# Sparse-expert kernel: ordering of the packed expert weights, the tile-load schedule around the loop's drain steps, and the storage of normalised activations per chunk

A Trainium2 kernel in raw Bass, reviewed for correctness before it was run.

## The reference

~~~python
import numpy as np
import jax
import jax.numpy as jnp
def _softmax(x, axis=-1):
    return jax.nn.softmax(x, axis=axis)
def _gelu(x):
    return jax.nn.gelu(x, approximate=True)
def _silu(x):
    return jax.nn.silu(x)
def _sigmoid(x):
    return jax.nn.sigmoid(x)
def _layernorm(x, axis=-1, eps=1e-05):
    m = jnp.mean(x, axis=axis, keepdims=True)
    v = jnp.var(x, axis=axis, keepdims=True)
    return (x - m) / jnp.sqrt(v + eps)
def _scatter_add(tgt, idx, src, axis=0):
    return tgt.at[idx].add(src)
def _segment_sum(src, seg, n):
    return jax.ops.segment_sum(src, seg, n)
kernel_name = 'mk_prb_d2_jaxref_r4_8b3d3a'
def setup_inputs(seed: int=0):
    np.random.seed(seed)
    _w = jnp.asarray
    def _L0_attn_setup():
        import jax, jax.numpy as jnp
        import numpy as np
        D_MODEL = 256
        N_HEADS = 16
        D_HEAD = D_MODEL // N_HEADS
        BLOCK = 128
        B, T = (2, 512)
        def _flash_attention(Q, K, V, block_size, scale):
            Bb, H, Tt, d = Q.shape
            n_blocks = Tt // block_size
            Kb = K.reshape(Bb, H, n_blocks, block_size, d).transpose(2, 0, 1, 3, 4)
            Vb = V.reshape(Bb, H, n_blocks, block_size, d).transpose(2, 0, 1, 3, 4)
            starts = jnp.arange(n_blocks) * block_size
            q_pos = jnp.arange(Tt)
            def step(carry, xs):
                m, l, acc = carry
                kb, vb, st = xs
                scores = scale * jnp.einsum('bhtd,bhsd->bhts', Q, kb)
                kv_pos = st + jnp.arange(block_size)
                future = kv_pos[None, :] > q_pos[:, None]
                scores = jnp.where(future[None, None], -jnp.inf, scores)
                m_new = jnp.maximum(m, jnp.max(scores, axis=-1, keepdims=True))
                p = jnp.exp(scores - m_new)
                corr = jnp.exp(m - m_new)
                l = corr * l + jnp.sum(p, axis=-1, keepdims=True)
                acc = corr * acc + jnp.einsum('bhts,bhsd->bhtd', p, vb)
                return ((m_new, l, acc), None)
            m0 = jnp.full((Bb, H, Tt, 1), -jnp.inf, dtype=jnp.float32)
            l0 = jnp.zeros((Bb, H, Tt, 1), dtype=jnp.float32)
            a0 = jnp.zeros((Bb, H, Tt, d), dtype=jnp.float32)
            (m, l, acc), _ = jax.lax.scan(step, (m0, l0, a0), (Kb, Vb, starts))
            return acc / jnp.maximum(l, 1e-12)
        key = jax.random.key(seed)
        ks = jax.random.split(key, 5)
        x = jax.random.normal(ks[0], (B, T, D_MODEL), dtype=jnp.float32)
        def init_w(k):
            return jax.random.normal(k, (D_MODEL, D_MODEL), dtype=jnp.float32) / np.sqrt(D_MODEL).astype(np.float32)
        return {'x': x, 'Wq': init_w(ks[1]), 'Wk': init_w(ks[2]), 'Wv': init_w(ks[3]), 'Wo': init_w(ks[4])}
    _L0_attn_in = _L0_attn_setup()
    def _L0_ffn_setup():
        import jax, jax.numpy as jnp
        import numpy as np
        D_MODEL = 256
        N_EXPERTS = 8
        TOP_K = 2
        key = jax.random.key(seed)
        ks = jax.random.split(key, 8)
        d, e = (D_MODEL, N_EXPERTS)
        s = 1.0 / np.sqrt(d)
        return {'x': jax.random.normal(ks[0], (4, 512, d), dtype=jnp.float32), 'W_gate': jax.random.uniform(ks[1], (d, e), jnp.float32, -s, s), 'b_gate': jax.random.uniform(ks[2], (e,), jnp.float32, -s, s), 'W1': jax.random.uniform(ks[3], (e, d, d), jnp.float32, -s, s), 'b1': jax.random.uniform(ks[4], (e, d), jnp.float32, -s, s), 'W2': jax.random.uniform(ks[5], (e, d, d), jnp.float32, -s, s), 'b2': jax.random.uniform(ks[6], (e, d), jnp.float32, -s, s)}
    _L0_ffn_in = _L0_ffn_setup()
    def _L1_attn_setup():
        import jax, jax.numpy as jnp
        import numpy as np
        B, N, D = (2, 512, 256)
        H = 16
        HD = D // H
        key = jax.random.key(seed)
        ks = jax.random.split(key, 5)
        scale = 1.0 / np.sqrt(D)
        return {'x': jax.random.normal(ks[0], (B, N, D), dtype=jnp.float32), 'Wq': jax.random.normal(ks[1], (D, D), dtype=jnp.float32) * scale, 'Wk': jax.random.normal(ks[2], (D, D), dtype=jnp.float32) * scale, 'Wv': jax.random.normal(ks[3], (D, D), dtype=jnp.float32) * scale, 'Wo': jax.random.normal(ks[4], (D, D), dtype=jnp.float32) * scale, 'bo': jnp.zeros((D,), dtype=jnp.float32)}
    _L1_attn_in = _L1_attn_setup()
    def _L1_ffn_setup():
        import jax, jax.numpy as jnp
        import numpy as np
        B, S, D = (4, 512, 256)
        O = 256
        E = 8
        K = 2
        key = jax.random.key(seed)
        k1, k2, k3, k4, k5 = jax.random.split(key, 5)
        scale = 1.0 / np.sqrt(D)
        x = jax.random.normal(k1, (B, S, D), dtype=jnp.float32)
        We = jax.random.uniform(k2, (E, D, O), dtype=jnp.float32, minval=-scale, maxval=scale)
        be = jax.random.uniform(k3, (E, O), dtype=jnp.float32, minval=-scale, maxval=scale)
        Wg = jax.random.uniform(k4, (D, E), dtype=jnp.float32, minval=-scale, maxval=scale)
        bg = jax.random.uniform(k5, (E,), dtype=jnp.float32, minval=-scale, maxval=scale)
        return {'x': x, 'We': We, 'be': be, 'Wg': Wg, 'bg': bg}
    _L1_ffn_in = _L1_ffn_setup()
    _d = {'L0_attn_x': _L0_attn_in['x'], 'L0_attn_Wq': _L0_attn_in['Wq'], 'L0_attn_Wk': _L0_attn_in['Wk'], 'L0_attn_Wv': _L0_attn_in['Wv'], 'L0_attn_Wo': _L0_attn_in['Wo'], 'L0_ffn_W_gate': _L0_ffn_in['W_gate'], 'L0_ffn_b_gate': _L0_ffn_in['b_gate'], 'L0_ffn_W1': _L0_ffn_in['W1'], 'L0_ffn_b1': _L0_ffn_in['b1'], 'L0_ffn_W2': _L0_ffn_in['W2'], 'L0_ffn_b2': _L0_ffn_in['b2'], 'L1_attn_Wq': _L1_attn_in['Wq'], 'L1_attn_Wk': _L1_attn_in['Wk'], 'L1_attn_Wv': _L1_attn_in['Wv'], 'L1_attn_Wo': _L1_attn_in['Wo'], 'L1_attn_bo': _L1_attn_in['bo'], 'L1_ffn_We': _L1_ffn_in['We'], 'L1_ffn_be': _L1_ffn_in['be'], 'L1_ffn_Wg': _L1_ffn_in['Wg'], 'L1_ffn_bg': _L1_ffn_in['bg']}
    _x0 = _d['L0_attn_x']
    _d['L0_attn_x'] = jax.random.normal(jax.random.fold_in(jax.random.key(seed), 1), (8, 1024, 256), dtype=_x0.dtype)
    del _x0
    return _d
def reference(L0_attn_x, L0_attn_Wq, L0_attn_Wk, L0_attn_Wv, L0_attn_Wo, L0_ffn_W_gate, L0_ffn_b_gate, L0_ffn_W1, L0_ffn_b1, L0_ffn_W2, L0_ffn_b2, L1_attn_Wq, L1_attn_Wk, L1_attn_Wv, L1_attn_Wo, L1_attn_bo, L1_ffn_We, L1_ffn_be, L1_ffn_Wg, L1_ffn_bg):
    def _L0_attn_ref(x, Wq, Wk, Wv, Wo):
        import jax, jax.numpy as jnp
        import numpy as np
        D_MODEL = 256
        N_HEADS = 16
        D_HEAD = D_MODEL // N_HEADS
        BLOCK = 128
        B, T = (2, 512)
        def _flash_attention(Q, K, V, block_size, scale):
            Bb, H, Tt, d = Q.shape
            n_blocks = Tt // block_size
            Kb = K.reshape(Bb, H, n_blocks, block_size, d).transpose(2, 0, 1, 3, 4)
            Vb = V.reshape(Bb, H, n_blocks, block_size, d).transpose(2, 0, 1, 3, 4)
            starts = jnp.arange(n_blocks) * block_size
            q_pos = jnp.arange(Tt)
            def step(carry, xs):
                m, l, acc = carry
                kb, vb, st = xs
                scores = scale * jnp.einsum('bhtd,bhsd->bhts', Q, kb)
                kv_pos = st + jnp.arange(block_size)
                future = kv_pos[None, :] > q_pos[:, None]
                scores = jnp.where(future[None, None], -jnp.inf, scores)
                m_new = jnp.maximum(m, jnp.max(scores, axis=-1, keepdims=True))
                p = jnp.exp(scores - m_new)
                corr = jnp.exp(m - m_new)
                l = corr * l + jnp.sum(p, axis=-1, keepdims=True)
                acc = corr * acc + jnp.einsum('bhts,bhsd->bhtd', p, vb)
                return ((m_new, l, acc), None)
            m0 = jnp.full((Bb, H, Tt, 1), -jnp.inf, dtype=jnp.float32)
            l0 = jnp.zeros((Bb, H, Tt, 1), dtype=jnp.float32)
            a0 = jnp.zeros((Bb, H, Tt, d), dtype=jnp.float32)
            (m, l, acc), _ = jax.lax.scan(step, (m0, l0, a0), (Kb, Vb, starts))
            return acc / jnp.maximum(l, 1e-12)
        Bx, Tx, _ = x.shape
        scale = 1.0 / np.sqrt(D_HEAD).astype(np.float32)
        def proj(W):
            y = jnp.einsum('btm,nm->btn', x, W)
            return y.reshape(Bx, Tx, N_HEADS, D_HEAD).transpose(0, 2, 1, 3)
        Q, K, V = (proj(Wq), proj(Wk), proj(Wv))
        O = _flash_attention(Q.astype(jnp.float32), K.astype(jnp.float32), V.astype(jnp.float32), BLOCK, scale)
        O = O.astype(x.dtype).transpose(0, 2, 1, 3).reshape(Bx, Tx, D_MODEL)
        return jnp.einsum('btm,nm->btn', O, Wo)
    def _L0_ffn_ref(x, W_gate, b_gate, W1, b1, W2, b2):
        import jax, jax.numpy as jnp
        import numpy as np
        D_MODEL = 256
        N_EXPERTS = 8
        TOP_K = 2
        B, T, d = x.shape
        xf = x.reshape(-1, d)
        scores = xf @ W_gate + b_gate
        topk_val, topk_idx = jax.lax.top_k(scores, TOP_K)
        onehot = jax.nn.one_hot(topk_idx, N_EXPERTS, dtype=xf.dtype)
        w = jnp.einsum('nk,nke->ne', topk_val, onehot)
        h = jax.nn.relu(jnp.einsum('nd,edh->neh', xf, W1) + b1)
        y = jnp.einsum('neh,ehd->ned', h, W2) + b2
        out = jnp.einsum('ned,ne->nd', y, w)
        return out.reshape(B, T, d)
    def _L1_attn_ref(x, Wq, Wk, Wv, Wo, bo):
        import jax, jax.numpy as jnp
        import numpy as np
        B, N, D = (2, 512, 256)
        H = 16
        HD = D // H
        b, n, _ = x.shape
        q = (x @ Wq.T).reshape(b, n, H, HD).transpose(0, 2, 1, 3)
        k = (x @ Wk.T).reshape(b, n, H, HD).transpose(0, 2, 1, 3)
        v = (x @ Wv.T).reshape(b, n, H, HD).transpose(0, 2, 1, 3)
        scores = jnp.einsum('bhqd,bhkd->bhqk', q, k) / jnp.sqrt(jnp.asarray(HD, x.dtype))
        causal = jnp.tril(jnp.ones((n, n), dtype=bool))
        scores = jnp.where(causal, scores, jnp.asarray(-jnp.inf, scores.dtype))
        probs = jax.nn.softmax(scores, axis=-1)
        out = jnp.einsum('bhqk,bhkd->bhqd', probs, v)
        out = out.transpose(0, 2, 1, 3).reshape(b, n, D)
        return out @ Wo.T + bo
    def _L1_ffn_ref(x, We, be, Wg, bg):
        import jax, jax.numpy as jnp
        import numpy as np
        B, S, D = (4, 512, 256)
        O = 256
        E = 8
        K = 2
        b, s, d = x.shape
        x_flat = x.reshape(-1, d)
        gates = jax.nn.softmax(x_flat @ Wg + bg, axis=-1)
        topk_gates, topk_idx = jax.lax.top_k(gates, K)
        topk_gates = topk_gates / jnp.sum(topk_gates, axis=1, keepdims=True)
        expert_out = jnp.einsum('nd,edo->neo', x_flat, We) + be
        selected = jnp.take_along_axis(expert_out, topk_idx[:, :, None], axis=1)
        out = jnp.sum(selected * topk_gates[:, :, None], axis=1)
        return out.reshape(b, s, -1)
    x = L0_attn_x
    xn = _layernorm(x, axis=-1)
    x = x + _L0_attn_ref(xn, L0_attn_Wq, L0_attn_Wk, L0_attn_Wv, L0_attn_Wo) + _L0_ffn_ref(xn, L0_ffn_W_gate, L0_ffn_b_gate, L0_ffn_W1, L0_ffn_b1, L0_ffn_W2, L0_ffn_b2)
    xn = _layernorm(x, axis=-1)
    x = x + _L1_attn_ref(xn, L1_attn_Wq, L1_attn_Wk, L1_attn_Wv, L1_attn_Wo, L1_attn_bo) + _L1_ffn_ref(xn, L1_ffn_We, L1_ffn_be, L1_ffn_Wg, L1_ffn_bg)
    return x
_drawn_inputs = setup_inputs
def setup_inputs(seed=0):
    import zlib
    import numpy as np
    out = dict(_drawn_inputs(seed))
    spreads = {'L1_attn_bo': (0.0, 0.1)}
    factors = {}
    for name, (base, spread) in spreads.items():
        noise = np.random.default_rng([zlib.crc32(name.encode()), seed]).standard_normal(out[name].shape)
        drawn = base * np.exp(spread * noise) if base else spread * noise
        out[name] = jnp.asarray(drawn.astype(out[name].dtype))
    for name, factor in factors.items():
        out[name] = (out[name] * factor).astype(out[name].dtype)
    return out
~~~

## The kernel before

This version failed with a data race:

~~~text
RaceCondition: Single-core race (core 0)
READ(w_tiles0) without proper synchronization with prior op WRITE(w_tiles0) that updates w_packed0 to 16, but this READ only waited on w_packed0 >= 0. Both are SDMA packets (numbered per (queue, engine) ring, over the whole run, in the order their producers registered them): prior is packets on HWDGE queue of Activation (qActDynamicHW) engines 0,1,2,3,4,5,6,7,8,9,10,11,12,13,14,15 (#0 on engine 0); current is packets on HWDGE queue of SP (qSPDynamicHW) engines 0,1,2,3,4,5,6,7,8,9,10,11,12,13,14,15 (#69 on engine 0): different DMA queues, and nothing but a waited semaphore orders packets across [cut]
Prior Instruction I-3235 : ACT DMACopy out=[dt.float32@w_tiles0_set:[[1026, 128], [256, 2], [1, 256]]] in=[dt.float32@in_w1_set:[[256, 128], [32768, 2], [1, 256]]] queue=qActDynamicHW mode=Copy oob_is_err=True cce_op=AluOpType.bypass single_packet=False ant_dge_precooked=False  update:S[w_packed0]+=16
Current Instruction I-178 :  SP DMACopy out=[dt.float32@wt_set:[[4104, 128], [1, 1026]], R64[SP_bcreg0_lo:SP_bcreg0_hi]] in=[dt.float32@w_tiles0_set:R[SP_tmp_176][[1026, 128], [1, 1026]], R64[SP_bcreg0_lo:SP_bcreg0_hi]] queue=qSPDynamicHW mode=Copy oob_is_err=True cce_op=AluOpType.bypass single_packet=False ant_dge_precooked=True  update:S[wt_loaded0]+=16
~~~

Parts that the change does not touch are left out, as marked.

~~~python
from contextlib import ExitStack
import concourse.bass as bass
from concourse import mybir
F32 = mybir.dt.float32
BF16 = mybir.dt.bfloat16
I32 = mybir.dt.int32
ALU = mybir.AluOpType
ACT = mybir.ActivationFunctionType
AX_X = mybir.AxisListType.X
P = 128
BANK = 512
NB, T, D = 8, 1024, 256
H, DH = 16, 16
E = 8
GR = 16
EPS = 1e-5
TINY = 1e-12
LOWEST = -3.0e38
LAYERS = 2
NT = T // P
KD = D // P
GH = 4
NG = H // GH
HS = 32
VW = DH + 1
VROW = H * VW + HS - VW
CH = T // BANK
STACK = 6 * DH
Q_PARTS = (0, 0, 0, 1, 1, 2)
K_PARTS = (0, 1, 2, 0, 1, 0)
MROWS = 2
SROWS = STACK + MROWS
HT = NT // CH
NSETS = CH * NG
UNITS = [(n, k) for n in range(NSETS) for k in range((n // NG + 1) * HT)]
NU = len(UNITS)
LAST = [max(u for u in range(NU) if UNITS[u][0] == n) for n in range(NSETS)]
DRAIN = 4
# ... lines 39 to 42 left out
NPIECES = ([0, 0, 2, 2, 3, 3, 3, 3] + [0] * 2 + [6, 6, 6, 7, 7] + [5] * 6 + [2] + [5] * 4 + [4] * 3 + [4] * 8 + [0]
           + [6] * 4 + [5] * 4 + [4] + [0])
STREAM = [(n, k) for n in range(3, NSETS + 3) for k in range(len(pieces_of(n)))]
assert len(NPIECES) == NU and sum(NPIECES) == len(STREAM)
PLACES = {0: (), 2: (0, 3), 3: (0, 2, 4), 4: (0, 2, 3, 5), 5: (0, 2, 3, 4, 5), 6: (0, 1, 2, 3, 4, 5),
          7: (0, 1, 2, 3, 4, 5, 6)}
TURNS = {}
# ... lines 50 to 53 left out
NTILE = 2 * BANK // P + E - 1
SLOTS = NTILE * P
TILES = CH * NTILE
XRING, WRING, YRING = 3, 4, 3
W_OUT, W_BIAS, W_ALL = KD * D, 2 * KD * D, 2 * KD * D + KD
TURN_AT = [1, 2, 3, 4, 5, 8, 9, 10, 11, 12, 14, 15, 17, 18, 20,
# ... lines 60 to 63 left out
GATES = (38, 12)
GATE_PLACES = ([1, 2, 3] + [5, 6, 7] + list(range(8, 16)) + list(range(16, 28)))
GATE_ROWS = tuple(a + 3 for a in GATES)
SCATTER = tuple(a + 6 for a in GATES)
GATHER = (24, NU)
LOAD_AT = [-2, -2, -1] + [max(TURN_AT[t - XRING] + 1, TURN_AT[t - WRING] + 2 if t >= WRING else 0,
                              SCATTER[1] + 2 if t >= NTILE else 0) for t in range(XRING, TILES)]
assert all(a < b for a, b in zip(LOAD_AT, TURN_AT))
COMBINE = (26, NU + 2)
LN1, XT1, PROJ1, V1 = 3, 5, (6, 6, 7, 7), (8, 9, 10, 11)
OT1, Y1 = LAST[NSETS - 1] + 3, LAST[NSETS - 1] + 4
NP = 2 * KD
# ... lines 76 to 116 left out
DIAG_NO = {u: n for n, u in enumerate(u for u in range(NU) if is_diag(u))}
NDIAG = len(DIAG_NO)
BEFORE = [(-1, s) for s in range(LN0, NU)]
BODY = [(l, s) for l in range(LAYERS) for s in range(NU + (DRAIN if l == LAYERS - 1 else 0))]
# ... lines 121 to 159 left out
MX, ST, BEGIN = uses()
LOOP_MX, LOOP_ST = BEGIN[0]
NMX, NST = len(MX) - LOOP_MX, len(ST) - LOOP_ST
assert NMX % 2 == NST % 2 == 0
def attention_moe_kernel(nc, A, out):
    ctx = ExitStack()
    with ctx:
        def sb(name, shape, dt=F32):
            return ctx.enter_context(nc.sbuf_tensor(name, shape, dt))
        def sem(name):
            return ctx.enter_context(nc.semaphore(name))
# ... lines 171 to 202 left out
        stats = sb("stats", [P, NT, 6])
        mv = sb("mv", [P, NT, 2])
        rstd = sb("rstd", [P, NT])
        half = sb("half", [P, NT])
        rmax = sb("rmax", [P, 2, GH * HT])
# ... lines 208 to 238 left out
        qk_dram = nc.dram_tensor("qk_parts", (CH, KD, 2, 3, P, BANK), BF16, kind="Internal").ap()
        w_dram = [nc.dram_tensor(f"w_tiles{l}", (E * P, n), F32, kind="Internal").ap()
                  for l, n in enumerate((W_ALL, KD * D))]
        xg_dram = [nc.dram_tensor(f"x_slots{c}", (SLOTS, D), F32, kind="Internal").ap() for c in range(CH)]
        y_dram = [nc.dram_tensor(f"y_slots{c}", (SLOTS, D), F32, kind="Internal").ap() for c in range(CH)]
        def bank(name):
            return ctx.enter_context(nc.psum_tensor(name, [P, BANK], F32))
# ... lines 246 to 251 left out
        w_attn = [sem(f"w_attn{l}") for l in range(LAYERS)]
        w_packed = [sem(f"w_packed{l}") for l in range(LAYERS)]
        slots_clear = sem("slots_clear")
        consts = sem("consts")
# ... lines 256 to 299 left out
        def at(i, l, per_round, n):
            return i * (LAYERS * per_round) + (l * per_round + n)
        def apart(eng):
            eng.sem_inc(waits_passed, 1)
        def ring(i, l, t, size):
            return i * (LAYERS * TILES // size) + (l * TILES + t) // size
        def place_of(l, t, size):
            return (l * TILES + t) % size
        def mx_no(i, *key):
            return i * NMX + MX[key]
# ... lines 310 to 315 left out
        def own_chain(eng, s, per_iter):
            count, before = [0], [0]
            def link(i, ins):
                count[0] += 1
                ins.then_inc(s, 1)
                eng.wait_ge(s, i * per_iter + (before[0] + count[0]))
                apart(eng)
            def enter_loop():
                before[0], count[0] = count[0], 0
# ... lines 325 to 328 left out
        def _(sp):
# ... lines 330 to 343 left out
            def store_parts(i, l, c, tile):
                for q in range(2):
                    sp.wait_ge(parts_ready, at(i, l, CH * NP, 2 + c * NP + tile * 2 + q + 1))
                    apart(sp)
                    sp.dma_start(qk_dram[c, tile, q].rearrange("a p t -> p a t"),
                                 parts[:, tile, q]).then_inc(qk_stored[tile], 16)
            def load_stack(i, l, n, q, buf, s):
                c, g = n // NG, n % NG
                sp.wait_ge(qk_stored[g // 2], at(i, l, CH * 32, (c + 1) * 32))
                apart(sp)
                row = (g % 2) * GH * DH
                src = qk_dram[c, g // 2, q, :, row:row + GH * DH, :].rearrange("a (h d) t -> a d h t", d=DH)
                for m, a in enumerate((K_PARTS, Q_PARTS)[q]):
                    sp.dma_start(buf[m * DH:(m + 1) * DH], src[a]).then_inc(s, 16)
            def scores_done(i, l, n):
                sp.wait_ge(st_read, st_done(i, l, "unit", LAST[n], GH - 1))
                apart(sp)
            def load_q(i, l, n):
                load_stack(i, l, n, 1, qs[:, n % NG], q_loaded[n % NG])
            def load_k(i, l, n):
                if n < NG:
                    load_stack(i, l, n, 0, k_first[:, n], k_first_loaded[n])
                else:
                    load_stack(i, l, n, 0, k_second[:, n % 2], k_second_loaded[n % 2])
            def load_maxima(i, l, n):
                sp.wait_ge(mx_read, mx_done(i, l, "turn", n))
                apart(sp)
                for a in range(MROWS):
                    row = qs[STACK + a:STACK + a + 1, n % NG].rearrange("p h (n q) -> p (h n) q", q=P)
                    sp.dma_start(row, mT[a * GH * HT:(a + 1) * GH * HT, :]).then_inc(mrow_loaded, 16)
            def load_tile(i, l, t):
                c, n = t // NTILE, t % NTILE
                if n == 0:
                    sp.wait_ge(scattered[c], at(i, l, 2 * HT * 16, 2 * HT * 16))
                    apart(sp)
                    sp.wait_ge(experts_ready, at(i, l, CH, c + 1))
                    apart(sp)
                sp.wait_ge(px_full, at(i, l, TILES, 3 + t - XRING + 1))
                apart(sp)
                sp.dma_start(xg[:, place_of(l, t, XRING)], xg_dram[c][n * P:(n + 1) * P]
                             ).then_inc(xg_loaded[place_of(l, t, XRING)], 16)
                sp.wait_ge(y_full, at(i, l, TILES, 4 + t - WRING + 1))
                apart(sp)
                e = sp.value_load(expert[0:1, c, n:n + 1], min_val=0, max_val=E - 1)
                width = W_ALL if l % LAYERS == 0 else KD * D
                sp.dma_start(wt[:, place_of(l, t, WRING), 0:width], w_dram[l % LAYERS][bass.ds(e * P, P)]
                             ).then_inc(wt_loaded[place_of(l, t, WRING)], 16)
            def store_tile(i, l, t):
                c, n = t // NTILE, t % NTILE
                if n == 0:
                    sp.wait_ge(combined, at(i, l, CH, 2 + c - CH + 1))
                    apart(sp)
                sp.wait_ge(y_read, at(i, l, TILES, 1 + t + 1))
                apart(sp)
                sp.dma_start(y_dram[c][n * P:(n + 1) * P], ys[:, place_of(l, t, YRING)]
                             ).then_inc(y_stored[place_of(l, t, YRING)], 16)
            def next_batch(i, c):
                sp.wait_ge(mx_read, mx_done(i, LAYERS - 1, "y", 2 * c + 1))
                apart(sp)
                load_x((i + 1) % NB, c)
                store_result(i, c)
            def step(i, l, s):
                for r, t in tiles_out(l, s, 1):
                    store_tile(i, r, t)
                for r, t in [(l, t) for t in range(TILES) if LOAD_AT[t] == s and l >= 0] + \
                            [(l + 1, t) for t in range(TILES) if LOAD_AT[t] == s - NU]:
                    load_tile(i, r, t)
                if turned(l, s) is not None:
                    load_maxima(i, l, turned(l, s))
                if l >= 0:
                    if s == PROJ1[1] + 1:
                        store_parts(i, l, 1, 0)
                        scores_done(i, l, 0)
                        load_q(i, l, 4)
                        load_k(i, l, 4)
                    if s == PROJ1[3] + 1:
                        store_parts(i, l, 1, 1)
                        scores_done(i, l, 1)
                        load_q(i, l, 5)
                        load_k(i, l, 5)
                    if s == LAST[2]:
                        scores_done(i, l, 2)
                        load_q(i, l, 6)
                    if s == LAST[3]:
                        scores_done(i, l, 3)
                        load_q(i, l, 7)
                    if s == LAST[4]:
                        scores_done(i, l, 4)
                        load_k(i, l, 6)
                    if s == Y0 and l == LAYERS - 1:
                        next_batch(i, 0)
                    if s == LAST[5]:
                        scores_done(i, l, 5)
                        load_k(i, l, 7)
                if s == PROJ0[1] + 1:
                    store_parts(i, l + 1, 0, 0)
                    for n in range(2):
                        load_q(i, l + 1, n)
                        load_k(i, l + 1, n)
                if s == PROJ0[3] + 1:
                    store_parts(i, l + 1, 0, 1)
                    if l < 0:
                        load_q(i, l + 1, 2)
                        load_k(i, l + 1, 2)
                        load_q(i, l + 1, 3)
# ... lines 449 to 480 left out
        def _(pool):
# ... lines 482 to 484 left out
            def deviations(i, l, c):
                ts = slice(c * HT, (c + 1) * HT)
                pool.wait_ge(stat_ready, at(i, l, CH, c + 1))
                apart(pool)
                link(i, pool.tensor_scalar(rstd[:, ts], mv[:, ts, 1], EPS, None, ALU.add))
                pool.tensor_tensor(rstd[:, ts], rstd[:, ts], half[:, 0:HT], ALU.pow).then_inc(rstd_ready, 1)
            def scatter(i, l, c):
                pool.wait_ge(slots_clear, 2 * CH * 16)
                pool.wait_ge(slots_ready, at(i, l, CH, c + 1))
                apart(pool)
                for k in range(2):
                    for t in range(HT):
                        pool.indirect_dma_start(
                            out=xg_dram[c], out_offset=bass.IndirectOffsetOnAxis(ap=slot[:, c, k, t:t + 1], axis=0),
                            in_=xn[:, c * HT + t], in_offset=None).then_inc(scattered[c], 16)
            def gather(i, l, c):
                for n in range(YRING):
                    pool.wait_ge(y_stored[n], i * (16 * LAYERS * TILES // YRING)
                                 + (1 + 16 * (l * TILES + (c + 1) * NTILE) // YRING))
                    apart(pool)
                pool.wait_ge(combined, at(i, l, CH, 2 + c))
                apart(pool)
                for k in range(2):
                    for t in range(HT):
# ... lines 509 to 512 left out
            def step(i, l, s):
# ... lines 514 to 517 left out
                if unit(l, s) is not None and is_diag(s):
                    pool.wait_ge(st_read, st_done(i, l, "unit", s, GH - 1))
                    apart(pool)
                    tri = probs[:, s % 2, :, 0:P]
                    pool.affine_select(out=tri, in_=tri, compare_op=ALU.is_ge, fill=0.0, base=0,
                                       pattern=[[0, GH], [1, P]], channel_multiplier=-1).then_inc(masked, 1)
                for c, n, r in projections(l, s - 1):
                    pool.wait_ge(mid_ready, at(i, r, CH * NP, c * NP + n + 1))
                    pool.tensor_tensor(parts[:, n // 2, n % 2, 2], rest[:, n % 2], parts[:, n // 2, n % 2, 1],
                                       ALU.subtract).then_inc(parts_ready, 1)
                for c, r in at_chunk(SCATTER, l, s):
                    scatter(i, r, c)
# ... lines 530 to 571 left out
        def _(act):
# ... lines 573 to 577 left out
            for e in range(E):
                rows = slice(e * P, (e + 1) * P)
                for m, w in enumerate((A["w1"], A["w2"])):
                    load(w_dram[0][rows, m * W_OUT:(m + 1) * W_OUT].rearrange("p (k n) -> p k n", k=KD),
                         w[e].rearrange("(k p) n -> p k n", p=P), w_packed[0])
                load(w_dram[0][rows, W_BIAS:W_ALL], A["b1"][:, e], w_packed[0])
            load(wqk[1][:, 0], A["wk"][1].rearrange("(k p) n -> p k n", p=P), w_attn[1])
            load(wqk[1][:, 1], A["wq"][1].rearrange("(k p) n -> p k n", p=P), w_attn[1])
# ... lines 586 to 589 left out
            for e in range(E):
                load(w_dram[1][e * P:(e + 1) * P].rearrange("p (k n) -> p k n", k=KD),
                     A["we"][e].rearrange("(k p) n -> p k n", p=P), w_packed[1])
            def full(i, *key):
                act.wait_ge(st_full, st_no(i, *key) + 1)
                return pst[ST[key] % 2]
            def exponentials(i, l, s, j):
                w = unit_cols(s)[1]
                if j == 0:
                    act.wait_ge(probs_used, at(i, l, NU, s + 1))
                ps = full(i, l, "unit", s, j)
                act.activation(probs[:, s % 2, j, 0:w], ps[:, 0:w], ACT.Exp, scale=DH ** -0.5).then_inc(st_read, 1)
            def take_tokens(i, l, t):
                act.wait_ge(px_full, at(i, l, TILES, 3 + t + 1))
                act.activation(xgT[:, t % 2].rearrange("p k q -> p (k q)"), px[:, 0:KD * P],
                               ACT.Copy).then_inc(px_read, 1)
            def take_hidden(i, l, t):
                act.wait_ge(h_full, i * TILES + (l // LAYERS * TILES + t + 1))
                for m in range(KD):
                    bias = W_BIAS + m
# ... lines 610 to 612 left out
            def take_result(i, l, t):
                act.wait_ge(y_stored[place_of(l, t, YRING)], i * (16 * LAYERS * TILES // YRING)
                            + (1 + 16 * ((l * TILES + t) // YRING)))
                apart(act)
                act.wait_ge(y_full, at(i, l, TILES, 4 + t + 1))
                act.activation(ys[:, place_of(l, t, YRING)], py[:, 0:D], ACT.Copy).then_inc(y_read, 1)
            def step(i, l, s):
# ... lines 620 to 630 left out
                for r, d in now(l, s):
                    n = ends_set(d - 1)
                    if r >= 0 and n is not None:
                        act.wait_ge(probs_used, at(i, r, NU, 2 + d))
                        act.activation(oraw[:], po[:], ACT.Copy).then_inc(o_read, 1)
                if unit(l, s) is not None:
# ... lines 637 to 647 left out
                for r, d in now(l, s):
# ... lines 649 to 655 left out
                    for c, at_step in enumerate((XT0, XT1)):
                        if d == at_step and (r >= 0 or c == 0):
                            for k in range(KD):
                                ps = full(i, r, "xT", c, k)
                                act.activation(xnT[:, k, c * BANK:(c + 1) * BANK], ps[:],
                                               ACT.Copy).then_inc(st_read, 1)
                    for c, n, r1 in projections(r, d):
                        if (r, c) != (-1, 0):
                            act.wait_ge(qk_stored[n // 2], at(i, r1, CH * 32, c * 32))
                        act.wait_ge(mx_full, mx_no(i, r, "proj", c, n) + 1)
                        act.activation(parts[:, n // 2, n % 2, 0], pmx[MX[r, "proj", c, n] % 2][:],
                                       ACT.Copy).then_inc(hi_ready, 1)
                    for t, r1 in value_tiles(r, d):
                        if l < 0:
                            act.wait_ge(consts, 2)
                        ps = full(i, r, "v", t)
                        dst = v[:, r1 % LAYERS, t, 0:H * VW].rearrange("p (h d) -> p h d", d=VW)[:, :, 0:DH]
                        act.activation(dst, ps[:, 0:D].rearrange("p (h d) -> p h d", d=DH), ACT.Copy)
                        act.activation(graw[:, t], ps[:, D:D + E], ACT.Copy).then_inc(st_read, 1)
            for l, s in BEFORE:
                step(0, l, s)
            with act.Fori(0, NB) as i:
                for l, s in BODY:
                    step(i, l, s)
        @block.vector
        def _(dve):
            for col, (s, n) in enumerate(((mx_read, 2), (combined, 2))):
                dve.memset(junk[:, col:col + 1], 0.0).then_inc(s, n)
            link, enter_loop, leave_loop = own_chain(dve, dve_done, LAYERS * (CH + 16 * CH + 5 * NSETS) + 7 * CH)
            def full(i, *key):
                dve.wait_ge(mx_full, mx_no(i, *key) + 1)
                return pmx[MX[key] % 2]
            def statistics(i, c):
                for t in range(c * HT, (c + 1) * HT):
                    ins = dve.bn_stats(stats[:, t], x[:, t])
                link(i, ins)
                for t in range(c * HT, (c + 1) * HT):
                    ins = dve.bn_aggr(mv[:, t], stats[:, t])
                ins.then_inc(stat_ready, 1)
            def normalise(i, l, c):
                dve.wait_ge(rstd_ready, at(i, l, CH, c + 1))
                for t in range(c * HT, (c + 1) * HT):
                    dve.tensor_scalar(xn[:, t - c * HT], x[:, t], mv[:, t, 0:1], rstd[:, t:t + 1], ALU.subtract,
                                      ALU.mult).then_inc(xn_ready, 1)
            def maximum(i, l, n, k):
                j, t, a, b = pieces_of(n)[k]
                col = j * HT + t % HT
                if k == 0 and (l, n) not in ((-1, NSETS), (-1, NSETS + 1)):
                    dve.wait_ge(msplit_ready, at(i, l, NSETS, n - 1))
                    apart(dve)
                src = full(i, l, "max", n, k)[:, 0:b - a]
                if b < (t + 1) * P:
                    dve.tensor_reduce(rmax0[:, col:col + 1], src, AX_X, ALU.max).then_inc(mx_read, 1)
                else:
                    apart(dve)
                    if a:
                        dve.wait_ge(mx_read, mx_done(i, l, "max", n, k - GH * HT))
                        apart(dve)
                    dve.tensor_tensor_reduce(
                        out=src, in0=src, in1=mask[:, BANK - (b - a):BANK], op0=ALU.add,
                        op1=ALU.max, scale=1.0, scalar=rmax0[:, col:col + 1] if a else LOWEST,
                        accum_out=rmax[:, n % 2, col:col + 1]).then_inc(mx_read, 1)
            def gates(i, l, c, part):
                ts = slice(c * HT, (c + 1) * HT)
                tile_e = lambda a: a[:, ts].unsqueeze(2).broadcast_to([P, HT, E])
                value, picked = gs[:, ts], gate[:, ts, 0:E]
                other = value.unsqueeze(2).broadcast_to([P, HT, E, E])
                own = value.unsqueeze(3).broadcast_to([P, HT, E, E])
                if part == 0:
                    if c == 0:
                        dve.wait_ge(st_read, st_done(i, l - 1, "v", HT - 1))
                    else:
                        dve.wait_ge(st_read, st_done(i, l, "v", NT - 1))
                    dve.wait_ge(w_attn[l % LAYERS], 96)
                    link(i, dve.tensor_tensor(value, graw[:, ts],
                                              bg[l % LAYERS][:].unsqueeze(1).broadcast_to([P, HT, E]), ALU.add))
                elif part == 1 and l % LAYERS == 1:
                    link(i, dve.tensor_reduce(gtot[:, ts], value, AX_X, ALU.max))
                elif part == 2 and l % LAYERS == 1:
                    dve.tensor_tensor(value, value, tile_e(gtot), ALU.subtract).then_inc(logits_ready, 1)
                elif part == 3 and l % LAYERS == 1:
                    dve.wait_ge(gexp_ready, i * CH + (c + 1))
# ... lines 738 to 755 left out
                elif part == 12:
                    pick = dve.scalar_tensor_tensor(out=picked, in0=rank[:, ts], scalar=1.5, in1=value,
                                                    op0=ALU.is_lt, op1=ALU.mult)
                    if l % LAYERS == 1:
                        link(i, pick)
                        link(i, dve.tensor_reduce(gtot[:, ts], picked, AX_X, ALU.add))
                    else:
                        pick.then_inc(gate_ready, 1)
                elif part == 13 and l % LAYERS == 1:
                    link(i, dve.reciprocal(ginv[:, ts], gtot[:, ts]))
                    dve.tensor_tensor(picked, picked, tile_e(ginv), ALU.mult).then_inc(gate_ready, 1)
                elif part == 14:
                    dve.wait_ge(mx_read, mx_done(i, l - 1 if c == 0 else l, "pos", c))
                    apart(dve)
                    link(i, dve.tensor_tensor(over[:], place[:, HT].unsqueeze(2).broadcast_to([P, E, HT]), steps[:],
                                              ALU.is_gt))
# ... lines 772 to 796 left out
                elif part == 24:
                    dve.wait_ge(gate_ready, at(i, l, CH, c + 1))
                    apart(dve)
                    for k in range(2):
                        ins = dve.scalar_tensor_tensor(out=gsel[:, k], in0=rank[:, ts], scalar=float(k), in1=picked,
# ... lines 802 to 817 left out
            def add_attention(i, l, c):
                dve.wait_ge(combined, at(i, l, CH, 2 + c + 1))
                apart(dve)
                if l == LAYERS - 1:
                    dve.wait_ge(mx_full, mx_no(i, l, "y", 2 * c + 1) + 1)
                for b in range(2 * c, 2 * c + 2):
                    ps = full(i, l, "y", b)
                    rows = slice(2 * b, 2 * b + 2)
                    dst = x[:, rows] if l == 0 else result[:, 2 * b - c * HT:2 * b - c * HT + 2]
                    dve.tensor_tensor(dst.rearrange("p t d -> p (t d)"), ps[:],
                                      x[:, rows].rearrange("p t d -> p (t d)"), ALU.add).then_inc(mx_read, 1)
            def combine(i, l, c):
                dve.wait_ge(gathered, at(i, l, CH * 2 * HT * 16, (c + 1) * 2 * HT * 16))
                apart(dve)
                for k in range(2):
                    for t in range(HT):
# ... lines 834 to 839 left out
            def split_maxima(i, l, n):
                dve.wait_ge(mx_read, mx_done(i, l, "max", n, len(pieces_of(n)) - 1))
                apart(dve)
                m = GH * HT
                link(i, dve.tensor_scalar(mrest[:], rmax[:, n % 2], -1.0, None, ALU.mult))
                link(i, dve.tensor_copy(mparts[:, 0:m], mrest[:]))
                link(i, dve.tensor_tensor(mrest[:], mrest[:], mparts[:, 0:m], ALU.subtract))
                dve.tensor_copy(mparts[:, m:2 * m], mrest[:]).then_inc(msplit_ready, 1)
            def turn_maxima(i, l, n):
                ps = full(i, l, "turn", n)
                if (l, n) != (-1, NSETS):
                    dve.wait_ge(mrow_loaded, at(i, l, NSETS * 32, 32 * n))
                dve.tensor_copy(mT[:], ps[:].bitcast(BF16)[0:MROWS * GH * HT, 0:P]).then_inc(mx_read, 1)
            def step(i, l, s):
# ... lines 854 to 871 left out
                for r, d in now(l, s):
# ... lines 873 to 884 left out
                    for c, n, r1 in projections(r, d):
# ... lines 886 to 888 left out
                        dve.tensor_tensor(rest[:, n % 2], pmx[MX[r, "proj", c, n] % 2][:],
                                          parts[:, n // 2, n % 2, 0], ALU.subtract).then_inc(mx_read, 1)
                if s == LN0:
                    if l == 0:
                        dve.wait_ge(mx_read, mx_done(i, l, "y", 1))
                    else:
                        dve.wait_ge(x_loaded[0], i * 16 + (16 if l < 0 else 32))
                    apart(dve)
                    statistics(i, 0)
# ... lines 898 to 916 left out
        def _(pe):
# ... lines 918 to 920 left out
            def mx(i, *key):
                pe.wait_ge(mx_read, mx_no(i, *key) + 1)
                return pmx[MX[key] % 2]
            def st(i, *key):
                pe.wait_ge(st_read, st_no(i, *key) + 1)
                return pst[ST[key] % 2]
            def scores(i, l, s, j):
# ... lines 928 to 934 left out
                ps = st(i, l, "unit", s, j)
                keys = k_first[:, n % NG] if k < HT else k_second[:, n % 2]
                pe.matmul(ps[:, 0:w], keys[0:SROWS, j, k % HT * P:(k % HT + 1) * P],
                          qs[0:SROWS, n % NG, j, a:a + w], start=True, stop=True).then_inc(st_full, 1)
            def maxima(i, l, s, m):
# ... lines 940 to 950 left out
                bk = mx(i, l, "max", n, k)
                keys = k_first[:, n % NG] if a == 0 else k_second[:, n % 2]
                pe.matmul(bk[:, 0:b - a], qs[0:STACK, n % NG, j, t % HT * P:(t % HT + 1) * P],
                          keys[0:STACK, j, 0:b - a], start=True, stop=True).then_inc(mx_full, 1)
            def turn_tokens(i, l, t):
                pe.wait_ge(xg_loaded[place_of(l, t, XRING)], i * (16 * LAYERS * TILES // XRING)
                           + 16 * ((l * TILES + t) // XRING + 1))
                pe.wait_ge(px_read, at(i, l, TILES, 1 + t))
                for k in range(KD):
                    mm = pe.transpose(px[:, k * P:(k + 1) * P], xg[:, place_of(l, t, XRING), k * P:(k + 1) * P], ident[:])
                mm.then_inc(px_full, 1)
            def weights_loaded(i, l, t):
                pe.wait_ge(wt_loaded[place_of(l, t, WRING)], i * (16 * LAYERS * TILES // WRING)
                           + 16 * ((l * TILES + t) // WRING + 1))
                return wt[:, place_of(l, t, WRING)]
            def hidden(i, l, t, m):
                w = weights_loaded(i, l, t)
                if m == 0:
                    pe.wait_ge(px_read, at(i, l, TILES, 1 + t + 1))
                    pe.wait_ge(h_read, i * TILES + (l // LAYERS * TILES + 1 + t))
                for k in range(KD):
                    a = k * D + m * P
# ... lines 973 to 976 left out
            def expert_out(i, l, t, k):
                w = weights_loaded(i, l, t)
                if k == 0:
                    if l % LAYERS == 0:
                        pe.wait_ge(h_read, i * TILES + (l // LAYERS * TILES + 1 + t + 1))
                    else:
                        pe.wait_ge(px_read, at(i, l, TILES, 1 + t + 1))
                    pe.wait_ge(y_read, at(i, l, TILES, 1 + t))
                a = (W_OUT if l % LAYERS == 0 else 0) + k * D
                mm = pe.matmul(py[:, 0:D], (hT if l % LAYERS == 0 else xgT)[:, t % 2, k], w[:, a:a + D],
                               start=(k == 0), stop=(k == KD - 1))
                if k == KD - 1:
# ... lines 989 to 1000 left out
            def attend(i, l, s):
                for r, d in now(l, s):
                    if r < 0 or not 1 <= d <= NU:
                        continue
                    u = d - 1
# ... lines 1006 to 1008 left out
                    if is_diag(u):
                        pe.wait_ge(masked, at(i, r, NDIAG, DIAG_NO[u] + 1))
                    else:
                        pe.wait_ge(st_read, st_done(i, r, "unit", u, GH - 1))
                    if k == 0:
# ... lines 1014 to 1018 left out
                    mm.then_inc(probs_used, 1)
            def turn(i, ps, src, k):
                for t in range(HT):
                    mm = pe.transpose(ps[:, t * P:(t + 1) * P], src[:, t, k * P:(k + 1) * P], ident[:])
                mm.then_inc(st_full, 1)
            def turn_maxima(i, l, n):
                pe.wait_ge(msplit_ready, at(i, l, NSETS, n + 1))
                bk = mx(i, l, "turn", n)
                apart(pe)
                pe.transpose(bk[:].bitcast(BF16)[0:MROWS * GH * HT, 0:P], mparts[:], identb[:]).then_inc(mx_full, 1)
            def turn_set(i, l, n):
# ... lines 1030 to 1034 left out
            def turn_output(i, l, c):
                pe.wait_ge(mx_read, mx_done(i, l, "out", (c + 1) * NG - 1))
                for k in range(KD):
                    turn(i, st(i, l, "oT", c, k), otok, k)
            def project_output(i, l, c):
                pe.wait_ge(st_read, st_done(i, l, "oT", c, KD - 1))
# ... lines 1041 to 1057 left out
            def project(i, l, c, n, r):
                pe.wait_ge(w_attn[r % LAYERS], 96)
                pe.wait_ge(st_read, st_done(i, l, "xT", c, KD - 1))
                ps = mx(i, l, "proj", c, n)
                tile, q = n // 2, n % 2
# ... lines 1063 to 1066 left out
            def values(i, l, t, r):
                ps = st(i, l, "v", t)
                for k in range(KD):
                    mm = pe.matmul(ps[:, 0:D + E], xnT[:, k, t * P:(t + 1) * P], wvg[r % LAYERS][:, k],
                                   start=(k == 0), stop=(k == KD - 1))
                mm.then_inc(st_full, 1)
            def step(i, l, s):
# ... lines 1074 to 1077 left out
                for r, t in middle:
                    hidden(i, r, t, 0)
                maxima(i, l, s, 0)
                scores(i, l, s, 0)
                maxima(i, l, s, 1)
                attend(i, l, s)
                if turned(l, s) is not None:
                    turn_maxima(i, l, turned(l, s))
                maxima(i, l, s, 2)
                scores(i, l, s, 1)
                for r, t in middle:
                    hidden(i, r, t, 1)
                maxima(i, l, s, 3)
                maxima(i, l, s, 4)
                scores(i, l, s, 2)
                for r, t in out:
                    expert_out(i, r, t, 0)
                maxima(i, l, s, 5)
                scores(i, l, s, 3)
                for r, t in out:
                    expert_out(i, r, t, 1)
                maxima(i, l, s, 6)
                for r, d in now(l, s):
                    if r >= 0 and ends_set(d - 2) is not None:
                        turn_set(i, r, ends_set(d - 2))
                    for c, at_step in enumerate((OT0, OT1)):
                        if r >= 0 and d == at_step:
                            turn_output(i, r, c)
                    for c, at_step in enumerate((Y0, Y1)):
                        if r >= 0 and d == at_step:
                            project_output(i, r, c)
                    if r == l:
                        for c, r1 in at_chunk(GATE_ROWS, l, s):
                            turn_gates(i, l, c, r1)
                            find_places(i, l, c, r1)
                    for c, at_step in enumerate((XT0, XT1)):
                        if d == at_step and (r >= 0 or c == 0):
                            pe.wait_ge(xn_ready, at(i, r + 1 - c, NT, (c + 1) * HT))
                            for k in range(KD):
                                turn(i, st(i, r, "xT", c, k), xn, k)
                    for c, n, r1 in projections(r, d):
                        project(i, r, c, n, r1)
                    for t, r1 in value_tiles(r, d):
                        values(i, r, t, r1)
            for l, s in BEFORE:
                step(0, l, s)
            with pe.Fori(0, NB) as i:
                for l, s in BODY:
                    step(i, l, s)
def kernel(**inputs):
    import numpy as np
    import concourse.bacc as bacc
    from concourse.bass_utils import run_bass_kernel_spmd
    g = {k: np.asarray(a) for k, a in inputs.items()}
    def biases(expert_bias, out_bias):
        rows = np.zeros((P, D), expert_bias.dtype)
        rows[:E] = expert_bias
        if out_bias is not None:
            rows[E] = out_bias
        return rows
    per_layer = {
        "wk": [g["L0_attn_Wk"].T, g["L1_attn_Wk"].T],
        "wq": [g["L0_attn_Wq"].T, g["L1_attn_Wq"].T],
        "wvg": [np.concatenate([g["L0_attn_Wv"].T, g["L0_ffn_W_gate"]], 1),
                np.concatenate([g["L1_attn_Wv"].T, g["L1_ffn_Wg"]], 1)],
        "wo": [g["L0_attn_Wo"].T, g["L1_attn_Wo"].T],
        "wbias": [biases(g["L0_ffn_b2"], None), biases(g["L1_ffn_be"], g["L1_attn_bo"])],
        "bg": [g["L0_ffn_b_gate"], g["L1_ffn_bg"]],
    }
    data = {"x": g["L0_attn_x"], "w1": g["L0_ffn_W1"], "w2": g["L0_ffn_W2"], "b1": g["L0_ffn_b1"].reshape(E, KD, P).transpose(2, 0, 1),
            "we": g["L1_ffn_We"]}
    nc = bacc.Bacc("TRN2", target_bir_lowering=False, num_devices=1)
    arrays, A = {}, {}
    def declare(name, a):
        a = np.ascontiguousarray(a)
        arrays[f"in_{name}"] = a
        return nc.dram_tensor(f"in_{name}", a.shape, mybir.dt.from_np(a.dtype), kind="ExternalInput").ap()
    for name, a in data.items():
        A[name] = declare(name, a)
    for name, both in per_layer.items():
        A[name] = [declare(f"{name}{l}", a) for l, a in enumerate(both)]
    out = nc.dram_tensor("out_0", (NB, T, D), F32, kind="ExternalOutput").ap()
# ... lines 1160 to 1163 left out
~~~

## The change

The change makes the SP queue wait until every packed expert-weight tensor of the layer has landed in DRAM before it fetches an expert's weights by a run-time index. It limits early loading of the next layer's tiles to the steps before the layer boundary, so the four drain steps of the last layer no longer issue loads that the next trip issues itself. It also gives each chunk of normalised tokens its own half of `xn`, so that the transposes and the scatter DMAs read the rows that belong to their chunk.

~~~diff
--- before.py
+++ after.py
@@ -381,8 +381,10 @@
                 sp.wait_ge(px_full, at(i, l, TILES, 3 + t - XRING + 1))
                 apart(sp)
                 sp.dma_start(xg[:, place_of(l, t, XRING)], xg_dram[c][n * P:(n + 1) * P]
                              ).then_inc(xg_loaded[place_of(l, t, XRING)], 16)
+                sp.wait_ge(w_packed[l % LAYERS], 16 * 3 * E if l % LAYERS == 0 else 16 * E)
+                apart(sp)
                 sp.wait_ge(y_full, at(i, l, TILES, 4 + t - WRING + 1))
                 apart(sp)
                 e = sp.value_load(expert[0:1, c, n:n + 1], min_val=0, max_val=E - 1)
                 width = W_ALL if l % LAYERS == 0 else KD * D
@@ -405,9 +407,9 @@
             def step(i, l, s):
                 for r, t in tiles_out(l, s, 1):
                     store_tile(i, r, t)
                 for r, t in [(l, t) for t in range(TILES) if LOAD_AT[t] == s and l >= 0] + \
-                            [(l + 1, t) for t in range(TILES) if LOAD_AT[t] == s - NU]:
+                            [(l + 1, t) for t in range(TILES) if LOAD_AT[t] == s - NU < 0]:
                     load_tile(i, r, t)
                 if turned(l, s) is not None:
                     load_maxima(i, l, turned(l, s))
                 if l >= 0:
@@ -694,9 +696,9 @@
                 ins.then_inc(stat_ready, 1)
             def normalise(i, l, c):
                 dve.wait_ge(rstd_ready, at(i, l, CH, c + 1))
                 for t in range(c * HT, (c + 1) * HT):
-                    dve.tensor_scalar(xn[:, t - c * HT], x[:, t], mv[:, t, 0:1], rstd[:, t:t + 1], ALU.subtract,
+                    dve.tensor_scalar(xn[:, t], x[:, t], mv[:, t, 0:1], rstd[:, t:t + 1], ALU.subtract,
                                       ALU.mult).then_inc(xn_ready, 1)
             def maximum(i, l, n, k):
                 j, t, a, b = pieces_of(n)[k]
                 col = j * HT + t % HT
@@ -1113,9 +1115,9 @@
                     for c, at_step in enumerate((XT0, XT1)):
                         if d == at_step and (r >= 0 or c == 0):
                             pe.wait_ge(xn_ready, at(i, r + 1 - c, NT, (c + 1) * HT))
                             for k in range(KD):
-                                turn(i, st(i, r, "xT", c, k), xn, k)
+                                turn(i, st(i, r, "xT", c, k), xn[:, c * HT:(c + 1) * HT], k)
                     for c, n, r1 in projections(r, d):
                         project(i, r, c, n, r1)
                     for t, r1 in value_tiles(r, d):
                         values(i, r, t, r1)
~~~

## The check

The check is the build for the chip, then a run in the instruction-level simulator with its race detector on. The run must end, and the outputs must be finite and agree with the reference within bounds. The ways it can end:

A. it passes
B. a data race: two accesses to the same memory (SBUF, PSUM or DRAM) that nothing orders, a PSUM bank conflict among them
C. a semaphore race: a wait that different increments can meet, or an increment or clear that is not ordered with a wait and can change what the wait sees
D. deadlock or hang: instructions wait on each other for ever, whether the build finds the cycle, the simulator stops, or the run times out
E. NaN or inf turns up in an output or on the way
F. wrong values: finite, but they differ from the reference by more than the check allows
G. a read of memory that was never written or still holds another tile's data, or an access out of bounds
H. the build refuses the kernel: no space, an operand or instruction that the hardware rules do not allow, or a check of the builder such as low-precision accumulation
I. the chip stops the program with an error

## The review, before the run

**Packed weights.** ACT's queue writes `w_dram`; SP's queue reads it in `load_tile`. The Trainium skill's DMA page says the two issuing queues are not ordered by themselves and that a transfer is complete only at its full increment of 16.
- Layer 0 issues two weight copies and one bias copy per expert: 8 × 3 × 16 = 384, and the wait is `16 * 3 * E` = 384.
- Layer 1 issues one copy per expert: 8 × 16 = 128, and the wait is `16 * E` = 128.
- Both are the full totals, so no subset of the increments can satisfy them.
- The copies are issued once, so a constant threshold holds for all eight trips.
- `l % LAYERS` sends the early loads at `l + 1 == 2` to semaphore 0.
- ACT issues the copies before its first `step`, so the new wait adds no visible cycle.

**Tile schedule.** `TURN_AT` starts 1, 2, 3, so `LOAD_AT[3]` is 2 and `LOAD_AT[4]` is 3.
- NU is 48, and the last layer runs steps 48 to 51. The old test therefore loaded tiles 3 and 4 at steps 50 and 51 and again in the next trip.
- `LOAD_AT[t] == s - NU < 0` is a chained comparison. It keeps only tiles 0 to 2, at steps 46, 46 and 47.
- Each tile of each layer is now loaded once, so the ring counts agree again. 60 tiles per trip divide by 3 and by 4, giving 320 per `xg_loaded` slot and 240 per `wt_loaded` slot.

**Ring reuse.**
- `xg`: tile N waits for `px_full` ≥ N+1. With three initial credits, that means tile N−3 was transposed.
- `wt`: tile N waits for `y_full` ≥ N+1. With four credits, that means `expert_out(N-4)` finished. ACT's bias read of `wt` comes before that through `h_read`.
- `ys`: `take_result` waits for `1 + 16*(N//3)`, which covers the previous store from that slot. `gather` waits for 80 more per chunk, which is five stores per slot.
- `y_dram`: the first store of a chunk waits for the previous layer's combine through `combined`.

**`xn`.** The writer is now `xn[:, t]`, the transpose reads `xn[:, c * HT:(c + 1) * HT]`, and the scatter already read `xn[:, c * HT + t]`, so all three agree.
- The earlier version built with index `c * HT + t` up to 7, which supports a declaration with NT entries.
- `xn_ready` rises by four per chunk. The waits are `8(r+1)+4` for chunk 0 and `8r+8` for chunk 1, which match.
- The overwrite in the next layer follows that chunk's combine and `add_attention`, or the `x_loaded` wait that sits behind them. The combine is behind `gathered`, `y_stored`, the expert matmuls, `xg_loaded` and SP's wait on `scattered[c]`, so the scatter has finished reading.
- PE's transposes come before projections whose `mx_full` DVE has waited for.

**DRAM slots.** `scatter` waits for `slots_clear`, and `load_tile` waits for all 8 × 16 = 128 increments of `scattered[c]`. The next scatter into the same chunk follows the combine that consumed the old tiles. Padding rows are covered by the initial clear or by older rows, assuming the omitted clear covers the whole tensor.

**PSUM and transient tiles.** `px`, `py` and the hidden bank are guarded by `px_read`, `y_read` and `h_read`. `xgT` and `hT` alternate by `t % 2`, and the next PE signal for a slot follows the last matmul that read it, if the omitted schedule runs `expert_out` one step after the transpose.

**Numerics.** Routing near a tie could flip an expert, but scores use fp32 matmuls and attention uses three-part bf16 splits.

**Least trusted place.** The earlier run stopped at the first weight load of the prologue, so the loop body was never exercised by it. The reuse of `result` between chunk stores deserves the least trust: `add_attention` shows no wait for an output store, and any such wait must be in omitted lines. The handover from drain steps to the next trip comes second.

Chances: A 0.46, B 0.19, C 0.06, D 0.08, E 0.03, F 0.11, G 0.04, H 0.02, I 0.01.

Forecast: A

## The result

The version passed the check. It also gave the right result on a Trainium2 chip.

## Why

**Packed weights.** The earlier run decides this place. It stopped on `READ(w_tiles0)`, issued from SP, against a write from ACT's queue. That read had "only waited on w_packed0 >= 0". The Trainium skill's DMA page says the issuing engine must wait for the full completion increment, because a shared engine or queue gives no order.

The new line is `sp.wait_ge(w_packed[l % LAYERS], 16 * 3 * E if l % LAYERS == 0 else 16 * E)`.
- Layer 0 issues three copies for each of eight experts, so the total is 8 × 3 × 16 = 384.
- Layer 1 issues one copy per expert, so the total is 8 × 16 = 128.
- Both thresholds are full totals, so no part of the copies can meet them.
- The fetch address comes from `value_load`, so any expert's rows may be read and the total is needed. A threshold of `16 * E` for layer 0 would have let the fetch start with up to two thirds of the increments missing (not run).
- The copies stand before ACT's first `step`, and they are issued once, so a constant threshold serves every trip.

**Tile schedule.** NU is 48, and the last layer runs to step 51. `LOAD_AT[3]` is 2 and `LOAD_AT[4]` is 3. Without `< 0`, step 50 would load tile 3 of the next round and step 51 would load tile 4. The next trip loads both again at its own steps 2 and 3.

The count shows what that slip would cost (not run).
- At step 50 of the last trip, i = 7, SP would wait for `px_full` of 7 × 60 + 60 + 4 = 484.
- `take_tokens` waits for `3 + t + 1`, which implies three starting credits. PE's 8 × 60 = 480 tiles bring the semaphore to 483.
- Nothing comes after PE's last trip, so SP's wait could never be met.
- In earlier trips the surplus 16 on `xg_loaded` and `wt_loaded` would let a later tile's wait pass too soon.

With `LOAD_AT[t] == s - NU < 0`, only tiles 0 to 2 are loaded ahead. Each trip then makes 60 loads, or 20 per `xg` slot and 15 per `wt` slot. These match the 320 and 240 per trip in the waits.

**`xn`.** Three places must agree on the row.
- DVE writes `xn[:, t]`.
- PE reads `xn[:, c * HT:(c + 1) * HT]`.
- Pool's scatter reads `xn[:, c * HT + t]`.

In the old form the write and the transpose used rows 0 to 3 for both chunks, while the scatter of chunk 1 read rows 4 to 7. The `normalise` shown never wrote those rows. Changing only the write would have made PE turn chunk 0's rows again for chunk 1 (not run).

The `xn_ready` waits are 16i + 8(r+1) + 4 for chunk 0 and 16i + 8r + 8 for chunk 1. They fit four increments per chunk.

Reuse of a row after the scatter's read is ordered by a chain. `load_tile` waits for `scattered[c]`, the expert work and `store_tile` follow, then `gather`, and `combine` waits for `gathered`. `add_attention` then waits for `combined`, before the next statistics of that chunk.

**What is not settled.** The earlier run stopped at the weight read, so no run shows what leaving out the schedule or `xn` edit does. Which of those two faults would have shown first is unknown. The declaration of `xn`, the starting credits of `px_full` and `y_full` and any guard on `result` lie in omitted lines. For these there are the pass, the chip run and at most indirect signs in the printed code, such as the old scatter index that reaches 7 and the `3 + t + 1` in `take_tokens`.

## On a chip

The simulator's pass leaves the real timing of DMA completions across queues open, and the Trainium skill's DMA page says those queues give no order without the full semaphore count. This version also gave the right result on a Trainium2 chip, which supports the waits but does not by itself show that every timing is covered.

## The review in hindsight

The forecast was right. Three steps decided it.
- The increments of `w_packed` were counted as 384 and 128 and matched against the new thresholds.
- `LOAD_AT[t] == s - NU < 0` was read as a chained comparison, which leaves only tiles 0 to 2.
- The writer, the transpose and the scatter were checked to name the same rows of `xn`.

One sentence claims more than the evidence shows: "The earlier run stopped at the first weight load of the prologue". The tool message names slot `wt_loaded0` and the first write of `w_packed0`, which fits that reading. It gives no step or trip, so the place is an inference.

The review also described the old duplicate loads only as a mismatch of ring counts. The sum at the last trip, 484 wanted against 483 available, was open to it and would have shown how much the `< 0` carries.

The place named as least trusted, `result`, held.

## What to carry to other kernels

When a DMA reads DRAM that another queue fills, check that the wait asks for the sum of all the increments due by then and that no later increment on the same semaphore can stand in for a missing one, and count that sum from the loops that issue the copies. When a software pipeline has drain steps beyond the loop's period, list which prefetches those steps issue, compare them with what the next trip issues, and check the last trip's waits against the final totals. When a buffer is split by chunk, compare the index in every writer and reader. A run that stops at its first race says nothing about faults further on.
